# A change to a kernel

A Trainium2 kernel in raw Bass for eight cores. Each change is traced through the code before it is run; then its result is given, and at the end why.

## The inputs

From the reference program:

~~~python
kernel_name = 'mk_flamingo_gated_d1_seqx_r8_2c33f2'
~~~

The reference program's inputs, by name, type and shape, before any split over the cores:

~~~text
x: float32 [128, 64, 128]
ctx_1024: float32 [128, 64, 128]
mask_BxS2_ff1: float32 [128, 64]
g_xattn: float32 [1]
g_ffn: float32 [1]
L0_xattn_wq: float32 [128, 128]
L0_xattn_bq: float32 [128]
L0_xattn_wk: float32 [128, 128]
L0_xattn_bk: float32 [128]
L0_xattn_wv: float32 [128, 128]
L0_xattn_bv: float32 [128]
L0_ffn_gate_w: float32 [16, 128]
L0_ffn_expert_bias: float32 [16]
L0_ffn_w1: float32 [16, 128, 128]
L0_ffn_w2: float32 [16, 128, 128]
L0_ffn_w3: float32 [16, 128, 128]
L0_ffn_sw1: float32 [128, 128]
L0_ffn_sw2: float32 [128, 128]
L0_ffn_sw3: float32 [128, 128]
~~~

## The kernel

This version passes the check below. Parts that the changes do not touch are left out, as marked.

~~~python
from contextlib import ExitStack
import numpy as np
import concourse.bass as bass
from concourse import mybir
F32 = mybir.dt.float32
F32R = mybir.dt.float32r
F16 = mybir.dt.float16
U32 = mybir.dt.uint32
ALU = mybir.AluOpType
ACT = mybir.ActivationFunctionType
AX_X = mybir.AxisListType.X
CORES = 8
BATCH_ALL, SEQ, DIM = 128, 64, 128
HEADS, DH = 16, 8
EXPERTS, TOP_K = 16, 4
BATCH = BATCH_ALL // CORES
TOKENS = BATCH * SEQ
TILES = TOKENS // 128
QT = 256
QB, QTILES = QT // SEQ, QT // 128
QUARTERS = TOKENS // QT
PROJ = ((0, 1), (1, 2), (2, 4))
CHUNKS = ((0, 2), (2, 4))
GROUPS, GH = 4, 4
PAIRS = HEADS // 2
TERMS = 3
SROWS = TERMS * 32 + 2
KROWS = SROWS + 2
VCOLS = 2 * DH + 1
STEPS = EXPERTS + 1
RING = 4
GATE_GROUPS = ((0, 1), (1, 3), (3, 7), (7, 11), (11, EXPERTS))
WARM = 7
SHIFT = 16.0
SHIFT_PAIR = float(np.full(2, SHIFT, np.float16).view(np.float32)[0])
SCALE = float(1.0 / np.sqrt(DH))
EPS = 1e-5
NEVER = 1e30
PIECES = ((0, 3), (3, 8), (8, 13), (13, STEPS))
PACK_A = {"wk3": GROUPS * 96, "bk3": GROUPS, "ident": 128}
PACK_B = {"wq3": GROUPS * 96, "wv": DIM, "bq3": GROUPS, "head": GH, "tanh_in": 2, "bv": DIM, "ebias": EXPERTS,
          "ids": EXPERTS, "gateT": EXPERTS, "wq": DIM, "wk": DIM, "bq": 1, "bk": 1}
def attend(q, fill):
    def ahead(step, quarter, *batches):
        if quarter >= QUARTERS:
            return []
        return [(step, quarter * QB + b) for b in batches] if batches else [(step, quarter)]
    n = 2 * QTILES * q
    early = q > 0
    third = ahead("scores", q + 1, 2) + ahead("max", q + 1, 2)
    fourth = ahead("scores", q + 1, 3) + ahead("max", q + 1, 3)
    slots = [[("st", n), ("st", n + 1)],
             [("st", n + 2)] + ahead("scores", q + 1, 0, 1) if q == 1 else third + [("st", n + 2)],
             ([("st", n + 3)] + third + fourth if q == 1 else fourth + [("st", n + 3)]) + ahead("neg", q + 1) + [("pv", n)],
             ahead("maxT", q + 1) + (ahead("diag", q + 2) if early else []),
             [("pv", n + 1), ("norm", 2 * q)],
             [("pv", n + 2)] + (ahead("scores", q + 2, 0) if early else []),
             [("pv", n + 3)] + (ahead("scores", q + 2, 1) if early else ahead("diag", q + 2)) +
             ([("norm", 2 * q + 1)] if q + 1 < QUARTERS else []),
             ahead("max", q + 2, 0, 1)]
    if q == 0:
        slots[2:4] = [fourth + [("st", n + 3)] + ahead("neg", q + 1), ahead("maxT", q + 1) + [("pv", n)]]
    if q == CHUNKS[0][1]:
        slots[1:4] = [third + fourth + ahead("neg", q + 1), [("st", n + 2)] + ahead("maxT", q + 1) + [("st", n + 3)], [("pv", n)]]
        slots[5:] = []
    return [step for i, slot in enumerate(slots) for step in slot + fill.get(i, [])]
def schedule():
    s = [("ln1_stats", 0), ("ln1_scale", 0), ("k_fast", 0), ("xT", 0), ("ln1_stats", 1), ("q_fast", 0), ("diag", 0)]
    s += [("q_slow", 1), ("k_slow", 1), ("q_rest", 1), ("k_rest", 1), ("q_stack", 1), ("k_stack", 1), ("scores", 0)]
    s += [("scores", 1), ("w_high", 0), ("max", 0), ("max", 1), ("scores", 2), ("scores", 3)]
    s += [("w_high", 1), ("w_high", 2), ("k_slow", 2), ("max", 2), ("max", 3)]
    s += [("neg", 0), ("maxT", 0), ("w_rest", 0), ("ln1_scale", 1), ("k_rest", 2), ("small", 0), ("v", 0), ("v_sum", 0), ("xT", 1)]
    s += [("q_slow", 2), ("v_split", 0), ("diag", 1), ("q_rest", 2)]
    s += attend(0, {0: [("scores", 4), ("scores", 5), ("max", 4), ("max", 5)],
                    3: [("q_stack", 2), ("k_stack", 2), ("v", 1), ("v_sum", 1)], 5: [("v_split", 1)], 6: [("w2_load", 0), ("w_rest", 1)]})
    s += attend(1, {0: [("w_rest", 2)], 2: [("v", 2)], 3: [("v_sum", 2), ("w2_high", 0), ("v_split", 2), ("ln2_stats", 0), ("w2_high", 1),
                                       ("w2_high", 2)]})
    s += attend(2, {1: [("ln2_stats", 1), ("w2_rest", 0), ("w2_rest", 1), ("w2_rest", 2)],
                    2: [("ln2_scale", 0), ("ln2_scale", 1)],
                    3: [("x2T", 0), ("x2T", 1), ("x2_rest", 0), ("x2_rest", 1)]})
    s += attend(3, {0: [("logits", 0)] + [("router", 0, part) for part in range(6)], 1: [("pv", 10), ("pv", 11)],
                    2: [("w_high", 3), ("gexp", 0), ("silu_table", 0), ("up", 0, 0), ("router", 0, 6), ("router", 0, 7)],
                    3: [("norm", 5), ("up", 0, 1), ("gateT", 0)], 5: [("up", 1, 0)]})
    table = {(0, 0): [("w_rest", 3)], (0, 1): [("w2_high", 3), ("norm", TILES - 1), ("ln2_stats", 2)],
             (0, 2): [("ln2_scale", 2), ("ln2_stats", 3)], (0, 3): [("ln2_scale", 3), ("w2_rest", 3)],
             (0, 4): [("x2T", 2)], (0, 5): [("x2_rest", 2), ("x2T", 3)], (0, 6): [("x2_rest", 3)],
             (0, 8): [("logits", 1), ("router", 1, 0), ("router", 1, 1)], (0, 9): [("router", 1, 2), ("router", 1, 3)],
             (0, 10): [("router", 1, 4)], (0, 11): [("router", 1, 5)],
             (0, 12): [("gexp", 1), ("router", 1, 6), ("router", 1, 7)], (0, 15): [("gateT", 1)],
             (1, 4): [("y", 0)], (1, 6): [("out", 0)]}
    for c in range(len(CHUNKS)):
        for step in range(STEPS):
            s += table.get((c, step), []) + [("ffn", c, step)]
    return s + [("downs", 1), ("y", 1), ("out", 1)]
def after(eng, sem, count):
    if count > 0:
        eng.wait_ge(sem, count)
def build(nc, x, ctxT, mask, pack_a, pack_b, w1T, w2T, w3T, out):
    with ExitStack() as ctx:
        def sb(name, shape, dt=F32):
            return ctx.enter_context(nc.sbuf_tensor(name, shape, dt))
        def sem(name):
            return ctx.enter_context(nc.semaphore(name))
        def sems(name, n):
            return [sem(f"{name}{i}") for i in range(n)]
        x_t = x.rearrange("b s d -> (b s) d").rearrange("(t p) d -> p t d", p=128)
        out_t = out.rearrange("b s d -> (b s) d").rearrange("(t p) d -> p t d", p=128)
        mask_scr = nc.dram_tensor("mask_scr", [2, TOKENS], F16, kind="Internal").ap()
        q_scr, k_scr = (nc.dram_tensor(n, [128, 2, TOKENS], F16, kind="Internal").ap() for n in ("q_scr", "k_scr"))
        gate_scr = nc.dram_tensor("gate_scr", [EXPERTS, TOKENS], F32, kind="Internal").ap()
        pack_a_s, pack_b_s = sb("pack_a_s", list(pack_a.shape)), sb("pack_b_s", list(pack_b.shape))
        const = {}
        for pack, widths in ((pack_a_s, PACK_A), (pack_b_s, PACK_B)):
            at = 0
            for name, width in widths.items():
                const[name] = pack[:, at:at + width]
                at += width
        wk3, bk3, ident = (const[n] for n in PACK_A)
        wq3, wv, bq3, head, tanh_in, bv, ebias, ids, gateT, wq, wk, bq, bk = (const[n] for n in PACK_B)
        id16 = sb("id16", [128, 128], F16)
        tanh_s, bv_s = sb("tanh_s", [128, 2]), sb("bv_s", [128, DIM])
        mask_s = sb("mask_s", [BATCH, SEQ])
        mask_h, mask_l = sb("mask_h", [BATCH, SEQ], F16), sb("mask_l", [BATCH, SEQ], F16)
# ... lines 124 to 129 left out
        att, x2, out_s = x1, xn, x_s
# ... lines 131 to 133 left out
        ctx_s, xnT = sb("ctx_s", [128, TOKENS]), sb("xnT", [128, TOKENS])
        LATE = TOKENS - QT * PROJ[0][1]
# ... lines 136 to 149 left out
        lg, biased, chosen, masked, shifted, gexp, gate = (
            sb(n, [128, TILES, EXPERTS]) for n in ("lg", "biased", "chosen", "masked", "shifted", "gexp", "gate"))
        top8, top8_at = sb("top8", [128, TILES, 8]), sb("top8_at", [128, TILES, 8], U32)
        top_at = sb("top_at", [128, TILES, 8])
        hit = sb("hit", [128, TOP_K, TILES, EXPERTS])
        top, gsum, ginv = (sb(n, [128, TILES]) for n in ("top", "gsum", "ginv"))
        gateTr = xnT[0:EXPERTS, :]
        CH = QT * max(b - a for a, b in CHUNKS)
        gated_hid = prob[2:4]
        silu, hid = ([m[:, 2 * i:2 * i + 2, :].rearrange("p r n -> p (r n)").bitcast(F32) for i in range(2)]
                          for m in (probs_l, probs_h))
        u_h, u_l = ([sb(f"{n}{i}", [128, CH], F32R) for i in range(3)] for n in ("u_h", "u_l"))
        gate_b = sb("gate_b", [128, EXPERTS, CH])
        STAGED = 3 * STEPS * 128
        staged = gate_b.rearrange("p e t -> p (e t)")[:, EXPERTS * CH - STAGED:]
        w1_in, w3_in, w2_in = (staged[:, i * STEPS * 128:(i + 1) * STEPS * 128].rearrange("p (e i) -> p e i", i=128)
                               for i in range(3))
        yT = v_s.rearrange("p t d -> p (t d)")[:, 0:CH]
        bank = [ctx.enter_context(nc.psum_tensor(f"bank{i}", [128, 512], F32)) for i in range(8)]
        H1, H3, Y, O, W, M = (0, 1), (2, 4), (3, 5), 4, (5, 6), 7
        K_BANKS = (0, 1, 2, 3)
        Q_BANKS = (4, 5, 6, 0)
        KEY_BANKS = (None, 7, 4)
        V_BANKS = (3, 2, 2)
        X2_BANKS = (2, 7, 5, 6)
        OUT_BANKS = (6, 7)
        def out_bank(t):
            return Y[0] if t % 2 else O
        d_pack_a, d_pack_b, d_mask, d_mask_scr, d_mask_k = (
            sem(n) for n in ("d_pack_a", "d_pack_b", "d_mask", "d_mask_scr", "d_mask_k"))
        d_x, d_ctx, d_out = sems("d_x", len(CHUNKS)), sems("d_ctx", len(PROJ)), sem("d_out")
        d_w1, d_w3, d_w2 = sems("d_w1_", len(PIECES)), sems("d_w3_", len(PIECES)), sem("d_w2")
        d_q_scr, d_q, d_k_scr, d_k = sem("d_q_scr"), sem("d_q"), sem("d_k_scr"), sem("d_k")
        d_max, d_scr = sems("d_max", QUARTERS), sem("d_scr")
        d_gate = sems("d_gate", len(GATE_GROUPS))
        c_tanh, c_mask, c_id16, c_gate, c_bv = (
            sem(f"c_{n}") for n in ("tanh", "mask", "id16", "gate", "bv"))
        z_stack, z_v, z_ones = sem("z_stack"), sem("z_v"), sem("z_ones")
        w_hi, w_lo, w2_hi, w2_lo = (sem(n) for n in ("w_hi", "w_lo", "w2_hi", "w2_lo"))
        ln_stats, ln_mv, ln_ve, ln_rs, ln_neg, ln_shift, ln1_xn, ln2_x2 = (
# ... lines 190 to 192 left out
        k3_mm, k3_hi, k3_lo, q3_mm, q3_hi, q3_lo = (
            sem(n) for n in ("k3_mm", "k3_hi", "k3_lo", "q3_mm", "q3_hi", "q3_lo"))
        q_mm, q_hi, q_lo, k_mm, k_hi, k_lo = (sem(n) for n in ("q_mm", "q_hi", "q_lo", "k_mm", "k_hi", "k_lo"))
# ... lines 196 to 199 left out
            sem(f"a_{n}") for n in ("st_mm", "p_exp", "p_lo", "pv_mm", "o_inv", "o_norm", "x1_add"))
        x2_t, x2_hi, x2_lo, lg_mm, r_chain, r_exp, g_done, g_t, g_c = (
            sem(f"r_{n}") for n in ("x2_t", "x2_hi", "x2_lo", "lg_mm", "chain", "exp", "done", "g_t", "g_c"))
        h1_mm, h3_mm, f_silu, f_hid, f_gated, f_uh, f_ul, w2_mm = (
            sem(f"f_{n}") for n in ("h1_mm", "h3_mm", "silu", "hid", "gated", "uh", "ul", "w2_mm"))
        y_c, y_t, y_out = sem("t_y_c"), sem("t_y_t"), sem("t_y_out")
        STACK = TERMS * 16
        LAST = STEPS * len(CHUNKS) - 1
        ROUTER, ROUTER_EXP = 13, 11
        def tiles(part):
            return range(part[0] * QTILES, part[1] * QTILES)
        def tile_slice(part):
            return slice(part[0] * QTILES, part[1] * QTILES)
        def cols(part):
            return slice(part[0] * QT, part[1] * QT)
        def width(part):
            return QT * (part[1] - part[0])
        def late(part):
            return slice(cols(part).start - width(PROJ[0]), cols(part).stop - width(PROJ[0]))
        def proj_of(q):
            return next(i for i, (a, b) in enumerate(PROJ) if a <= q < b)
        def chunk_of(q):
            return next(i for i, (a, b) in enumerate(CHUNKS) if a <= q < b)
        def expert(f):
            c, s = divmod(f, STEPS)
            return s - 1 if c == 0 else (s + 1) % STEPS - 1
        def gated_ready(eng, f):
            if expert(f) < 0:
                eng.wait_ge(f_hid, f + 1)
            else:
                eng.wait_ge(f_gated, gated(f + 1))
        def probs_done(eng, f):
            if f < 2:
                eng.wait_ge(pv_mm, 2 * TILES - RING + 2 * f + 2)
                eng.wait_ge(p_lo, 2 * TILES - 1 + f)
        def gated(f):
            return sum(expert(i) >= 0 for i in range(f))
        def v_view(m, t, b):
            return m[64 * b:64 * b + 64, t, :, b * VCOLS:b * VCOLS + 2 * DH]
        def v_rows(t, b):
            return v_s[64 * b:64 * b + 64, t, :].rearrange("p t (a d) -> p t a d", a=PAIRS)
        def half_tiles(c, half):
            a = CHUNKS[c][0] * QTILES + half * QTILES
            return slice(a, a + QTILES)
        def diag_slot(q):
            return slice(q % 2 * QB, q % 2 * QB + QB)
        def stack_batches(q):
            return q_stack[0:SROWS, :, q * QT:(q + 1) * QT].rearrange("r g (b n) -> r b g n", n=SEQ)
        def spread_maxima(eng, q):
            eng.wait_ge(m_c, q + 1)
            eng.dma_start(
                q_diag[SROWS:KROWS, diag_slot(q), :, :, :].rearrange("h b g (a j) s -> h (b g a) (j s)", j=2),
                maxT_s[:, q, :]).then_inc(d_max[q], 16)
        block = ctx.enter_context(nc.Block())
        @block.sync
        def _(sp):
            def load_x(i):
                sp.dma_start(x_s[:, tile_slice(CHUNKS[i]), :], x_t[:, tile_slice(CHUNKS[i]), :]).then_inc(d_x[i], 16)
            def load_ctx(i):
                sp.dma_start(ctx_s[:, cols(PROJ[i])], ctxT[:, cols(PROJ[i])]).then_inc(d_ctx[i], 16)
            def load_weights(n):
                a, b = PIECES[n]
                for w_in, w, landed in ((w1_in, w1T, d_w1[n]), (w3_in, w3T, d_w3[n])):
                    sp.dma_start(w_in[:, a:b, :], w.rearrange("p (e i) -> p e i", i=128)[:, a:b, :]).then_inc(landed, 16)
# ... lines 264 to 280 left out
            for step, n, *more in schedule():
# ... lines 282 to 286 left out
                if step in ("q_stack", "k_stack"):
# ... lines 288 to 292 left out
                    for r, part in enumerate(terms):
                        sp.dma_start(stack[32 * r:32 * r + 32, :, at],
                                     scr[:, part, at].rearrange("(g p) n -> p g n", p=32)).then_inc(landed, 16)
                if step == "maxT" and n > 1:
                    spread_maxima(sp, n)
                if step == "w2_load":
                    sp.wait_ge(d_max[1], 16)
                    sp.dma_start(w2_in[:, :, :], w2T.rearrange("p (e i) -> p e i", i=128)).then_inc(d_w2, 16)
                if step == "gateT":
                    at = cols(CHUNKS[n])
                    sp.wait_ge(g_c, n + 1)
                    sp.dma_start(gate_scr[:, at], gateTr[:, at]).then_inc(d_scr, 16)
                    sp.wait_ge(d_scr, 16 * (n + 1))
                    for experts, landed in zip(GATE_GROUPS, d_gate):
                        group = slice(*experts)
                        if n == 0 and group.stop * CH > EXPERTS * CH - STAGED:
                            sp.wait_ge(w_lo, 2 * len(PIECES))
                            if group.stop * CH > EXPERTS * CH - STAGED // 3:
                                sp.wait_ge(w2_lo, len(PIECES))
                        if n > 0:
                            sp.wait_ge(f_gated, EXPERTS * (n - 1) + group.stop)
                        sp.dma_start(gate_b[:, group, :], gate_scr[group, at].partition_broadcast(128)).then_inc(landed, 16)
                if step == "out":
                    for half in range(2):
                        at = half_tiles(n, half)
                        sp.wait_ge(y_out, 2 * n + half + 1)
                        sp.dma_start(out_t[:, at, :], out_s[:, at, :]).then_inc(d_out, 16)
            sp.wait_ge(d_out, 2 * 16 * len(CHUNKS))
        @block.tensor
        def _(pe):
            frees = {}
            def take(i, semaphore, count):
                if i in frees:
                    pe.wait_ge(*frees[i])
                frees[i] = (semaphore, count)
                return bank[i]
            def down(f):
                c, s = divmod(f, STEPS)
                w = expert(f) + 1
                if s == 0:
                    take(Y[c], y_c, 2 * c + 2)
                if c == 0 and w in [a for a, _ in PIECES]:
                    pe.wait_ge(w2_lo, [a for a, _ in PIECES].index(w) + 1)
                pe.wait_ge(f_uh, f + 1)
                pe.matmul(bank[Y[c]][:, 0:CH], w2_h[:, w, :], u_h[f % 3][:, :], start=(s == 0), stop=False)
                pe.matmul(bank[Y[c]][:, 0:CH], w2_l[:, w, :], u_h[f % 3][:, :], start=False, stop=False)
                pe.wait_ge(f_ul, f + 1)
                pe.matmul(bank[Y[c]][:, 0:CH], w2_h[:, w, :], u_l[f % 3][:, :], start=False,
                          stop=(s == STEPS - 1)).then_inc(w2_mm, 1)
            taken = []
            def up(f, which):
                c, w = f // STEPS, expert(f) + 1
                at = cols(CHUNKS[c])
                if which == 0:
                    pe.wait_ge(x2_lo, CHUNKS[c][1])
                    if c == 0 and w in [a for a, _ in PIECES]:
                        pe.wait_ge(w_lo, 2 * [a for a, _ in PIECES].index(w) + 2)
                    dst, hi, lo, done = take(H1[f % 2], f_silu, f + 1), w1_h, w1_l, h1_mm
                else:
                    dst, hi, lo, done = take(H3[f % 2], f_hid, f + 1), w3_h, w3_l, h3_mm
                pe.matmul(dst[:, :], hi[:, w, :], x2_h[:, at], start=True, stop=False)
                pe.matmul(dst[:, :], lo[:, w, :], x2_h[:, at], start=False, stop=False)
                pe.matmul(dst[:, :], hi[:, w, :], x2_l[:, at], start=False, stop=True).then_inc(done, 1)
            pe.wait_ge(z_v, 1)
            for _ in range(WARM):
                pe.matmul(bank[M][:, :], v_l[:, 0, 0:4, :].rearrange("p a c -> p (a c)")[:, 0:128],
                          v_l.rearrange("p t a c -> p (t a c)")[:, 0:512], start=True, stop=True)
            for step, n, *more in schedule():
# ... lines 361 to 457 left out
                    last.then_inc(lg_mm, 1)
                if step == "gateT":
                    pe.wait_ge(g_done, n + 1)
                    dst = take(M, g_c, n + 1)
                    for i, t in enumerate(tiles(CHUNKS[n])):
                        last = pe.transpose(dst[0:EXPERTS, i * 128:(i + 1) * 128], gate[:, t, :], ident)
                    last.then_inc(g_t, 1)
                if step == "ffn":
                    s, = more
# ... lines 467 to 470 left out
                        down(f - 3)
                    if (f, 1) not in taken:
                        up(f, 1)
                if step == "up":
                    up(n, more[0])
                    taken.append((n, more[0]))
                if step == "downs":
                    for f in range(LAST - 3, LAST + 1):
                        down(f)
                if step == "out":
                    for half, i in enumerate(OUT_BANKS):
                        pe.wait_ge(y_c, 2 * n + half + 1)
                        dst = take(i, y_out, 2 * n + half + 1)
                        for j in range(QTILES):
                            t = half * QTILES + j
                            last = pe.transpose(dst[:, j * 128:(j + 1) * 128], yT[:, t * 128:(t + 1) * 128], ident)
                        last.then_inc(y_t, 1)
        @block.scalar
        def _(act):
# ... lines 490 to 493 left out
            def round_u(f):
                gated_ready(act, f)
                after(act, w2_mm, f - 2)
                act.activation(u_h[f % 3][:, :], gated_hid[f % 2][:, :], ACT.Copy).then_inc(f_uh, 1)
            for step, n, *more in schedule():
# ... lines 499 to 514 left out
                if step == "q_fast":
                    act.wait_ge(d_pack_b, 16)
                    for g in range(GROUPS):
                        act.wait_ge(q3_mm, g + 1)
                        act.activation(q_stack[0:96, g, cols(PROJ[0])], bank[Q_BANKS[g]][0:96, 0:width(PROJ[0])],
                                       ACT.Identity, bias=bq3[0:96, g:g + 1]).then_inc(q3_hi, 1)
                    act.activation(tanh_s[:, :], tanh_in, ACT.Tanh).then_inc(c_tanh, 1)
                if step == "w_high":
                    at = slice(*PIECES[n])
                    for w_in, hi, landed in ((w1_in, w1_h, d_w1[n]), (w3_in, w3_h, d_w3[n])):
                        act.wait_ge(landed, 16)
                        act.activation(hi[:, at, :], w_in[:, at, :], ACT.Copy).then_inc(w_hi, 1)
                if step == "w2_high":
                    at = slice(*PIECES[n])
# ... lines 529 to 554 left out
                if step == "x2T":
                    act.wait_ge(x2_t, n + 1)
                    act.activation(x2_h[:, n * QT:(n + 1) * QT], bank[X2_BANKS[n]][:, 0:QT], ACT.Copy).then_inc(x2_hi, 1)
                if step == "gexp":
                    at = tile_slice(CHUNKS[n])
                    act.wait_ge(r_chain, ROUTER * n + ROUTER_EXP)
                    act.activation(gexp[:, at, :], shifted[:, at, :], ACT.Silu if n else ACT.Exp).then_inc(r_exp, 1)
                if step == "gateT":
                    act.wait_ge(g_t, n + 1)
                    act.wait_ge(q3_lo, GROUPS)
                    act.wait_ge(q_mm, len(PROJ) - 1)
                    act.activation(gateTr[:, cols(CHUNKS[n])], bank[M][0:EXPERTS, 0:CH], ACT.Copy).then_inc(g_c, 1)
                if step == "ffn":
                    f = STEPS * n + more[0]
                    probs_done(act, f)
                    act.wait_ge(h1_mm, f + 1)
                    after(act, f_hid, f - 1)
                    act.activation(silu[f % 2][:, :], bank[H1[f % 2]][:, :], ACT.Silu).then_inc(f_silu, 1)
                    if f > 0:
                        round_u(f - 1)
# ... lines 575 to 587 left out
        def _(dve):
# ... lines 589 to 604 left out
            def normalise(part):
                dve.wait_ge(ln_rs, n_ln[0])
                for t in tiles(part):
                    last = dve.tensor_scalar(xn[:, t, :], x_s[:, t, :], mv[:, 0, t, 0:1], rs[:, 0, t:t + 1],
                                             ALU.subtract, ALU.mult)
                last.then_inc(ln1_xn, 1)
            n_chain = [0]
            def router(c, part):
                ts, nt = tile_slice(CHUNKS[c]), len(tiles(CHUNKS[c]))
                def link(ins):
                    ins.then_inc(r_chain, 1)
                    n_chain[0] += 1
                    dve.wait_ge(r_chain, n_chain[0])
                def over_tokens(a):
                    return a.unsqueeze(1).to_broadcast([128, nt, EXPERTS])
                def over_experts(a):
                    return a.unsqueeze(2).to_broadcast([128, nt, EXPERTS])
# ... lines 622 to 658 left out
                elif part == 7:
                    link(dve.tensor_reduce(gsum[:, ts], gexp[:, ts, :], AX_X, ALU.add))
                    link(dve.reciprocal(ginv[:, ts], gsum[:, ts]))
                    dve.tensor_tensor(gate[:, ts, :], gexp[:, ts, :], over_experts(ginv[:, ts]), ALU.mult).then_inc(g_done, 1)
            def rest_u(f):
                dve.wait_ge(f_uh, f + 1)
                dve.tensor_tensor(u_l[f % 3][:, :], gated_hid[f % 2][:, :], u_h[f % 3][:, :].bitcast(F32),
                                  ALU.subtract).then_inc(f_ul, 1)
            for step, n, *more in schedule():
                if step == "k_fast":
                    dve.wait_ge(d_mask, 16)
                    dve.tensor_scalar(mask_s[:, :], mask_s[:, :], -1.0, 10000.0 / SCALE / SHIFT, ALU.add,
                                      ALU.mult).then_inc(c_mask, 1)
                    dve.wait_ge(c_mask, 1)
                    dve.tensor_copy(mask_h[:, :], mask_s[:, :]).then_inc(c_mask, 1)
                    dve.wait_ge(c_mask, 2)
# ... lines 675 to 772 left out
                if step == "ffn":
                    s, = more
                    f = STEPS * n + s
                    probs_done(dve, f)
                    dve.wait_ge(h3_mm, f + 1)
                    dve.wait_ge(f_silu, f + 1)
                    if expert(f) < 0:
                        after(dve, f_ul, f - 1)
                        dst = gated_hid[f % 2]
                    else:
                        after(dve, f_gated, gated(f - 1))
                        dst = hid[f % 2]
                    dve.tensor_tensor(dst[:, :], silu[f % 2][:, :], bank[H3[f % 2]][:, :], ALU.mult).then_inc(f_hid, 1)
                    if f > 0:
                        rest_u(f - 1)
                if step == "downs":
                    rest_u(LAST)
                if step == "out":
                    for half, i in enumerate(OUT_BANKS):
                        at = half_tiles(n, half)
                        dve.wait_ge(y_t, 2 * n + half + 1)
                        dve.tensor_tensor(out_s[:, at, :], bank[i][:, 0:QT].rearrange("p (t d) -> p t d", d=DIM),
                                          x1[:, at, :], ALU.add).then_inc(y_out, 1)
        @block.gpsimd
        def _(pool):
            for m in (v_l, v_h):
                pool.memset(m.rearrange("p t a c -> p (t a c)").bitcast(F32), 0.0).then_inc(z_v, 1)
            pool.memset(mhalf[:, :], -0.5).then_inc(z_half, 1)
            pool.wait_ge(z_half, 1)
            for i, m in enumerate((q_stack, k_stack)):
                pool.memset(m[TERMS * 32:KROWS, :, :].rearrange("r g t -> r (g t)").bitcast(F32),
                            SHIFT_PAIR).then_inc(z_stack, 1)
                pool.wait_ge(z_stack, i + 1)
            n_ln = [0]
            def inverse_deviation(which, part):
                ts = tile_slice(part)
                n_ln[0] += 1
                pool.wait_ge(ln_ve, n_ln[0])
                pool.tensor_tensor(rs[:, which, ts], ve[:, which, ts], mhalf[:, 0:len(tiles(part))],
                                   ALU.pow).then_inc(ln_rs, 1)
            for step, n, *more in schedule():
                if step == "ln1_stats":
                    inverse_deviation(0, CHUNKS[n])
                if step == "ln2_stats":
                    inverse_deviation(1, (n, n + 1))
                    ts = tile_slice((n, n + 1))
                    pool.wait_ge(ln_rs, n_ln[0])
                    pool.wait_ge(ln_neg, n + 1)
                    pool.tensor_tensor(shift[:, ts], neg_mean[:, ts], rs[:, 1, ts], ALU.mult).then_inc(ln_shift, 1)
                if step == "xT" and n == 0:
                    pool.wait_ge(d_pack_a, 16)
                    pool.tensor_copy(id16[:, :], ident).then_inc(c_id16, 1)
                if step == "v_split":
                    at = tile_slice(PROJ[n])
                    pool.wait_ge(v_hi, n + 1)
                    for b in range(2):
                        pool.tensor_tensor(v_view(v_l, at, b), v_rows(at, b), v_view(v_h, at, b),
                                           ALU.subtract).then_inc(v_lo, 1)
                        pool.wait_ge(v_lo, 2 * n + b + 1)
                if step == "w_rest":
                    at = slice(*PIECES[n])
                    for i, (w_in, hi, lo) in enumerate(((w1_in, w1_h, w1_l), (w3_in, w3_h, w3_l))):
                        pool.wait_ge(w_hi, 2 * n + i + 1)
                        pool.tensor_tensor(lo[:, at, :], w_in[:, at, :], hi[:, at, :].bitcast(F32),
                                           ALU.subtract).then_inc(w_lo, 1)
                if step == "st":
                    pool.wait_ge(p_exp, n + 1)
                    after(pool, pv_mm, n + 1 - RING)
                    pool.tensor_tensor(prob_l[n % RING][:, :], prob[n % RING][:, :], prob_h[n % RING][:, :],
                                       ALU.subtract).then_inc(p_lo, 1)
                if step == "norm":
                    pool.wait_ge(o_norm, n + 1)
                    pool.tensor_tensor(x1[:, n, :], x_s[:, n, :], att[:, n, :], ALU.add).then_inc(x1_add, 1)
                if step == "ffn" and expert(STEPS * n + more[0]) >= 0:
                    f = STEPS * n + more[0]
                    e = expert(f)
                    for experts, landed in zip(GATE_GROUPS, d_gate):
                        if e == experts[0]:
                            pool.wait_ge(landed, 16 * (n + 1))
                    probs_done(pool, f)
                    pool.wait_ge(f_hid, f + 1)
                    after(pool, f_ul, f - 1)
                    pool.tensor_tensor(gated_hid[f % 2][:, :], hid[f % 2][:, :], gate_b[:, e, :], ALU.mult).then_inc(f_gated, 1)
def kernel(x, ctx_1024, mask_BxS2_ff1, g_xattn, g_ffn, L0_xattn_wq, L0_xattn_bq, L0_xattn_wk, L0_xattn_bk,
           L0_xattn_wv, L0_xattn_bv, L0_ffn_gate_w, L0_ffn_expert_bias, L0_ffn_w1, L0_ffn_w2, L0_ffn_w3,
           L0_ffn_sw1, L0_ffn_sw2, L0_ffn_sw3):
    import concourse.bacc as bacc
    from concourse.bass_utils import run_bass_kernel_spmd
    def turned(w, shared_w):
        w = np.concatenate([np.asarray(shared_w)[None], np.asarray(w)], 0)
        return w.transpose(2, 0, 1).reshape(w.shape[2], -1)
    def threefold(a):
        a = np.asarray(a).reshape(-1, GROUPS, 1, 32)
        return np.broadcast_to(a, (a.shape[0], GROUPS, TERMS, 32)).reshape(a.shape[0], -1)
    def spread(a):
        a = np.asarray(a).reshape(1, -1)
        return np.broadcast_to(a, (128, a.shape[1]))
    def padded(a):
        return np.concatenate([a, np.zeros((128 - a.shape[0], a.shape[1]), np.float32)], 0)
    rows = np.arange(SROWS)
    head_rows = np.where(rows[:, None] < 32 * TERMS, rows[:, None] % 32 // DH == np.arange(GH), True)
    parts = {
        "ident": np.eye(128, dtype=np.float32),
        "wk3": threefold(np.asarray(L0_xattn_wk).T), "wq3": threefold(np.asarray(L0_xattn_wq).T),
        "bk3": padded(threefold(np.asarray(L0_xattn_bk)[None]).reshape(GROUPS, -1).T),
        "bq3": padded(threefold(np.asarray(L0_xattn_bq)[None]).reshape(GROUPS, -1).T),
        "wq": np.asarray(L0_xattn_wq).T, "wk": np.asarray(L0_xattn_wk).T, "wv": np.asarray(L0_xattn_wv).T,
        "bq": np.asarray(L0_xattn_bq).reshape(DIM, 1), "bk": np.asarray(L0_xattn_bk).reshape(DIM, 1),
        "bv": spread(L0_xattn_bv), "ebias": spread(L0_ffn_expert_bias),
        "tanh_in": np.concatenate([spread(g_xattn), spread(g_ffn)], 1),
        "head": padded(head_rows.astype(np.float32)), "ids": spread(np.arange(EXPERTS, dtype=np.float32)),
        "gateT": np.asarray(L0_ffn_gate_w).T,
    }
    shared = {
        "pack_a": np.concatenate([parts[n] for n in PACK_A], 1),
        "pack_b": np.concatenate([parts[n] for n in PACK_B], 1),
        "w1T": turned(L0_ffn_w1, L0_ffn_sw1), "w2T": turned(L0_ffn_w2, L0_ffn_sw2),
        "w3T": turned(L0_ffn_w3, L0_ffn_sw3),
    }
    x, ctx_1024, mask = (np.asarray(a) for a in (x, ctx_1024, mask_BxS2_ff1))
    feeds = []
    for c in range(CORES):
        mine = slice(c * BATCH, (c + 1) * BATCH)
        own = {"x": x[mine], "ctxT": ctx_1024[mine].reshape(TOKENS, DIM).T, "mask": mask[mine]}
        feeds.append({name: np.ascontiguousarray(a) for name, a in {**own, **shared}.items()})
    nc = bacc.Bacc("TRN2", target_bir_lowering=False, num_devices=1)
    args = {name: nc.dram_tensor(f"in_{name}", a.shape, mybir.dt.from_np(a.dtype), kind="ExternalInput").ap()
            for name, a in feeds[0].items()}
    out = nc.dram_tensor("out_dram", (BATCH, SEQ, DIM), F32, kind="ExternalOutput").ap()
    build(nc, out=out, **args)
    arrays = [{f"in_{name}": a for name, a in f.items()} for f in feeds]
    r = run_bass_kernel_spmd(nc, arrays, core_ids=list(range(CORES)))
    return np.concatenate([r.results[c]["out_dram"] for c in range(CORES)], axis=0)
~~~

## The check

Each version is built for the chip and then run in the instruction-level simulator with its race detector on. The run must end, and the outputs must be finite and agree with the reference within bounds. A version can fail by a data race, a semaphore race, a deadlock, NaN or inf, wrong values, a read of memory that it has not written, or a refusal by the build. The simulator fills memory that was never written with NaN and refuses most reads of bytes that still belong to an earlier tile. The race detector takes semaphore waits and drains, with what follows from them, as order. Queue order serves between TensorE's matmuls and transposes, except in the row-tile case below; on another engine it does not order a compute instruction's write after an earlier compute instruction's read, whatever the distance. It also counts as data races, when nothing orders them, two engines on one PSUM bank and 32-partition quadrant, reads included; two matmuls from different row tiles of one tiling mode into one bank and quadrant; and two Pool instructions in which different Q7 cores both read or both write the same 16 partitions, the cores being counted from each operand's start partition. A wait on an engine's compute instruction covers its earlier compute instructions. Most reads of SBUF or PSUM bytes last written under another tensor's name are refused, padding included.

## Change 1, to the kernel above

~~~diff
--- before.py
+++ after.py
@@ -5,6 +5,7 @@
 F32 = mybir.dt.float32
 F32R = mybir.dt.float32r
 F16 = mybir.dt.float16
+BF16 = mybir.dt.bfloat16
 U32 = mybir.dt.uint32
 ALU = mybir.AluOpType
 ACT = mybir.ActivationFunctionType
@@ -29,7 +30,7 @@
 VCOLS = 2 * DH + 1
 STEPS = EXPERTS + 1
 RING = 4
-GATE_GROUPS = ((0, 1), (1, 3), (3, 7), (7, 11), (11, EXPERTS))
+GROWS = 3 * EXPERTS
 WARM = 7
 SHIFT = 16.0
 SHIFT_PAIR = float(np.full(2, SHIFT, np.float16).view(np.float32)[0])
@@ -39,7 +40,7 @@
 PIECES = ((0, 3), (3, 8), (8, 13), (13, STEPS))
 PACK_A = {"wk3": GROUPS * 96, "bk3": GROUPS, "ident": 128}
 PACK_B = {"wq3": GROUPS * 96, "wv": DIM, "bq3": GROUPS, "head": GH, "tanh_in": 2, "bv": DIM, "ebias": EXPERTS,
-          "ids": EXPERTS, "gateT": EXPERTS, "wq": DIM, "wk": DIM, "bq": 1, "bk": 1}
+          "ids": EXPERTS, "pick": EXPERTS, "gateT": EXPERTS, "wq": DIM, "wk": DIM, "bq": 1, "bk": 1}
 def attend(q, fill):
     def ahead(step, quarter, *batches):
         if quarter >= QUARTERS:
@@ -107,7 +108,6 @@
         out_t = out.rearrange("b s d -> (b s) d").rearrange("(t p) d -> p t d", p=128)
         mask_scr = nc.dram_tensor("mask_scr", [2, TOKENS], F16, kind="Internal").ap()
         q_scr, k_scr = (nc.dram_tensor(n, [128, 2, TOKENS], F16, kind="Internal").ap() for n in ("q_scr", "k_scr"))
-        gate_scr = nc.dram_tensor("gate_scr", [EXPERTS, TOKENS], F32, kind="Internal").ap()
         pack_a_s, pack_b_s = sb("pack_a_s", list(pack_a.shape)), sb("pack_b_s", list(pack_b.shape))
         const = {}
         for pack, widths in ((pack_a_s, PACK_A), (pack_b_s, PACK_B)):
@@ -116,8 +116,8 @@
                 const[name] = pack[:, at:at + width]
                 at += width
         wk3, bk3, ident = (const[n] for n in PACK_A)
-        wq3, wv, bq3, head, tanh_in, bv, ebias, ids, gateT, wq, wk, bq, bk = (const[n] for n in PACK_B)
-        id16 = sb("id16", [128, 128], F16)
+        wq3, wv, bq3, head, tanh_in, bv, ebias, ids, pick, gateT, wq, wk, bq, bk = (const[n] for n in PACK_B)
+        id16, idb = sb("id16", [128, 128], F16), sb("idb", [128, 128], BF16)
         tanh_s, bv_s = sb("tanh_s", [128, 2]), sb("bv_s", [128, DIM])
         mask_s = sb("mask_s", [BATCH, SEQ])
         mask_h, mask_l = sb("mask_h", [BATCH, SEQ], F16), sb("mask_l", [BATCH, SEQ], F16)
@@ -153,17 +153,15 @@
         top_at = sb("top_at", [128, TILES, 8])
         hit = sb("hit", [128, TOP_K, TILES, EXPERTS])
         top, gsum, ginv = (sb(n, [128, TILES]) for n in ("top", "gsum", "ginv"))
-        gateTr = xnT[0:EXPERTS, :]
+        gate3 = sb("gate3", [128, TILES, 3, EXPERTS], BF16)
+        gate3T = sb("gate3T", [GROWS, TOKENS], BF16)
+        rows_of = sb("rows_of", [GROWS, EXPERTS, 128], BF16)
         CH = QT * max(b - a for a, b in CHUNKS)
         gated_hid = prob[2:4]
         silu, hid = ([m[:, 2 * i:2 * i + 2, :].rearrange("p r n -> p (r n)").bitcast(F32) for i in range(2)]
                           for m in (probs_l, probs_h))
         u_h, u_l = ([sb(f"{n}{i}", [128, CH], F32R) for i in range(3)] for n in ("u_h", "u_l"))
-        gate_b = sb("gate_b", [128, EXPERTS, CH])
-        STAGED = 3 * STEPS * 128
-        staged = gate_b.rearrange("p e t -> p (e t)")[:, EXPERTS * CH - STAGED:]
-        w1_in, w3_in, w2_in = (staged[:, i * STEPS * 128:(i + 1) * STEPS * 128].rearrange("p (e i) -> p e i", i=128)
-                               for i in range(3))
+        w1_in, w3_in, w2_in = (sb(n, [128, STEPS, 128]) for n in ("w1_in", "w3_in", "w2_in"))
         yT = v_s.rearrange("p t d -> p (t d)")[:, 0:CH]
         bank = [ctx.enter_context(nc.psum_tensor(f"bank{i}", [128, 512], F32)) for i in range(8)]
         H1, H3, Y, O, W, M = (0, 1), (2, 4), (3, 5), 4, (5, 6), 7
@@ -171,8 +169,9 @@
         Q_BANKS = (4, 5, 6, 0)
         KEY_BANKS = (None, 7, 4)
         V_BANKS = (3, 2, 2)
-        X2_BANKS = (2, 7, 5, 6)
-        OUT_BANKS = (6, 7)
+        X2_BANKS = (2, 7, 7, 7)
+        G_BANKS, FREE_Y = ((6, 5), (6, 3)), 6
+        OUT_BANKS = ((7, 7), (0, 1))
         def out_bank(t):
             return Y[0] if t % 2 else O
         d_pack_a, d_pack_b, d_mask, d_mask_scr, d_mask_k = (
@@ -180,10 +179,9 @@
         d_x, d_ctx, d_out = sems("d_x", len(CHUNKS)), sems("d_ctx", len(PROJ)), sem("d_out")
         d_w1, d_w3, d_w2 = sems("d_w1_", len(PIECES)), sems("d_w3_", len(PIECES)), sem("d_w2")
         d_q_scr, d_q, d_k_scr, d_k = sem("d_q_scr"), sem("d_q"), sem("d_k_scr"), sem("d_k")
-        d_max, d_scr = sems("d_max", QUARTERS), sem("d_scr")
-        d_gate = sems("d_gate", len(GATE_GROUPS))
-        c_tanh, c_mask, c_id16, c_gate, c_bv = (
-            sem(f"c_{n}") for n in ("tanh", "mask", "id16", "gate", "bv"))
+        d_max = sems("d_max", QUARTERS)
+        c_tanh, c_mask, c_id16, c_idb, c_rows, c_gate, c_bv = (
+            sem(f"c_{n}") for n in ("tanh", "mask", "id16", "idb", "rows", "gate", "bv"))
         z_stack, z_v, z_ones = sem("z_stack"), sem("z_v"), sem("z_ones")
         w_hi, w_lo, w2_hi, w2_lo = (sem(n) for n in ("w_hi", "w_lo", "w2_hi", "w2_lo"))
         ln_stats, ln_mv, ln_ve, ln_rs, ln_neg, ln_shift, ln1_xn, ln2_x2 = (
@@ -200,12 +198,12 @@
             sem(f"a_{n}") for n in ("st_mm", "p_exp", "p_lo", "pv_mm", "o_inv", "o_norm", "x1_add"))
         x2_t, x2_hi, x2_lo, lg_mm, r_chain, r_exp, g_done, g_t, g_c = (
             sem(f"r_{n}") for n in ("x2_t", "x2_hi", "x2_lo", "lg_mm", "chain", "exp", "done", "g_t", "g_c"))
-        h1_mm, h3_mm, f_silu, f_hid, f_gated, f_uh, f_ul, w2_mm = (
-            sem(f"f_{n}") for n in ("h1_mm", "h3_mm", "silu", "hid", "gated", "uh", "ul", "w2_mm"))
+        h1_mm, h3_mm, g_mm, f_silu, f_hid, f_gated, f_uh, f_ul, w2_mm = (
+            sem(f"f_{n}") for n in ("h1_mm", "h3_mm", "g_mm", "silu", "hid", "gated", "uh", "ul", "w2_mm"))
         y_c, y_t, y_out = sem("t_y_c"), sem("t_y_t"), sem("t_y_out")
         STACK = TERMS * 16
         LAST = STEPS * len(CHUNKS) - 1
-        ROUTER, ROUTER_EXP = 13, 11
+        ROUTER, ROUTER_EXP = 17, 11
         def tiles(part):
             return range(part[0] * QTILES, part[1] * QTILES)
         def tile_slice(part):
@@ -232,6 +230,9 @@
             if f < 2:
                 eng.wait_ge(pv_mm, 2 * TILES - RING + 2 * f + 2)
                 eng.wait_ge(p_lo, 2 * TILES - 1 + f)
+        def gate_bank(f):
+            c, e = f // STEPS, expert(f)
+            return G_BANKS[c][e % 2 if c == 0 or e >= FREE_Y else 0]
         def gated(f):
             return sum(expert(i) >= 0 for i in range(f))
         def v_view(m, t, b):
@@ -298,20 +299,6 @@
                 if step == "w2_load":
                     sp.wait_ge(d_max[1], 16)
                     sp.dma_start(w2_in[:, :, :], w2T.rearrange("p (e i) -> p e i", i=128)).then_inc(d_w2, 16)
-                if step == "gateT":
-                    at = cols(CHUNKS[n])
-                    sp.wait_ge(g_c, n + 1)
-                    sp.dma_start(gate_scr[:, at], gateTr[:, at]).then_inc(d_scr, 16)
-                    sp.wait_ge(d_scr, 16 * (n + 1))
-                    for experts, landed in zip(GATE_GROUPS, d_gate):
-                        group = slice(*experts)
-                        if n == 0 and group.stop * CH > EXPERTS * CH - STAGED:
-                            sp.wait_ge(w_lo, 2 * len(PIECES))
-                            if group.stop * CH > EXPERTS * CH - STAGED // 3:
-                                sp.wait_ge(w2_lo, len(PIECES))
-                        if n > 0:
-                            sp.wait_ge(f_gated, EXPERTS * (n - 1) + group.stop)
-                        sp.dma_start(gate_b[:, group, :], gate_scr[group, at].partition_broadcast(128)).then_inc(landed, 16)
                 if step == "out":
                     for half in range(2):
                         at = half_tiles(n, half)
@@ -353,6 +340,14 @@
                 pe.matmul(dst[:, :], hi[:, w, :], x2_h[:, at], start=True, stop=False)
                 pe.matmul(dst[:, :], lo[:, w, :], x2_h[:, at], start=False, stop=False)
                 pe.matmul(dst[:, :], hi[:, w, :], x2_l[:, at], start=False, stop=True).then_inc(done, 1)
+            def gate_rows(f):
+                c, e = f // STEPS, expert(f)
+                if e < 0:
+                    return
+                pe.wait_ge(g_c, c + 1)
+                pe.wait_ge(c_rows, 1)
+                dst = take(gate_bank(f), f_gated, gated(f + 1))
+                pe.matmul(dst[:, :], rows_of[:, e, :], gate3T[:, cols(CHUNKS[c])], start=True, stop=True).then_inc(g_mm, 1)
             pe.wait_ge(z_v, 1)
             for _ in range(WARM):
                 pe.matmul(bank[M][:, :], v_l[:, 0, 0:4, :].rearrange("p a c -> p (a c)")[:, 0:128],
@@ -458,9 +453,11 @@
                     last.then_inc(lg_mm, 1)
                 if step == "gateT":
                     pe.wait_ge(g_done, n + 1)
+                    pe.wait_ge(c_idb, 1)
                     dst = take(M, g_c, n + 1)
                     for i, t in enumerate(tiles(CHUNKS[n])):
-                        last = pe.transpose(dst[0:EXPERTS, i * 128:(i + 1) * 128], gate[:, t, :], ident)
+                        last = pe.transpose(dst[0:GROWS, :].bitcast(BF16)[:, i * 128:(i + 1) * 128],
+                                            gate3[:, t, :, :].rearrange("p r e -> p (r e)"), idb[:, :])
                     last.then_inc(g_t, 1)
                 if step == "ffn":
                     s, = more
@@ -471,6 +468,7 @@
                         down(f - 3)
                     if (f, 1) not in taken:
                         up(f, 1)
+                    gate_rows(f)
                 if step == "up":
                     up(n, more[0])
                     taken.append((n, more[0]))
@@ -478,12 +476,13 @@
                     for f in range(LAST - 3, LAST + 1):
                         down(f)
                 if step == "out":
-                    for half, i in enumerate(OUT_BANKS):
+                    for half, i in enumerate(OUT_BANKS[n]):
                         pe.wait_ge(y_c, 2 * n + half + 1)
-                        dst = take(i, y_out, 2 * n + half + 1)
+                        if half == 0 or i != OUT_BANKS[n][0]:
+                            take(i, y_out, 2 * n + 2)
                         for j in range(QTILES):
                             t = half * QTILES + j
-                            last = pe.transpose(dst[:, j * 128:(j + 1) * 128], yT[:, t * 128:(t + 1) * 128], ident)
+                            last = pe.transpose(bank[i][:, t * 128:(t + 1) * 128], yT[:, t * 128:(t + 1) * 128], ident)
                         last.then_inc(y_t, 1)
         @block.scalar
         def _(act):
@@ -519,6 +518,8 @@
                         act.activation(q_stack[0:96, g, cols(PROJ[0])], bank[Q_BANKS[g]][0:96, 0:width(PROJ[0])],
                                        ACT.Identity, bias=bq3[0:96, g:g + 1]).then_inc(q3_hi, 1)
                     act.activation(tanh_s[:, :], tanh_in, ACT.Tanh).then_inc(c_tanh, 1)
+                    act.activation(rows_of[:, :, :], pick[0:GROWS, :].unsqueeze(2).to_broadcast([GROWS, EXPERTS, 128]),
+                                   ACT.Copy).then_inc(c_rows, 1)
                 if step == "w_high":
                     at = slice(*PIECES[n])
                     for w_in, hi, landed in ((w1_in, w1_h, d_w1[n]), (w3_in, w3_h, d_w3[n])):
@@ -561,9 +562,8 @@
                     act.activation(gexp[:, at, :], shifted[:, at, :], ACT.Silu if n else ACT.Exp).then_inc(r_exp, 1)
                 if step == "gateT":
                     act.wait_ge(g_t, n + 1)
-                    act.wait_ge(q3_lo, GROUPS)
-                    act.wait_ge(q_mm, len(PROJ) - 1)
-                    act.activation(gateTr[:, cols(CHUNKS[n])], bank[M][0:EXPERTS, 0:CH], ACT.Copy).then_inc(g_c, 1)
+                    act.activation(gate3T[:, cols(CHUNKS[n])], bank[M][0:GROWS, :].bitcast(BF16)[:, 0:CH],
+                                   ACT.Copy).then_inc(g_c, 1)
                 if step == "ffn":
                     f = STEPS * n + more[0]
                     probs_done(act, f)
@@ -659,11 +659,14 @@
                 elif part == 7:
                     link(dve.tensor_reduce(gsum[:, ts], gexp[:, ts, :], AX_X, ALU.add))
                     link(dve.reciprocal(ginv[:, ts], gsum[:, ts]))
-                    dve.tensor_tensor(gate[:, ts, :], gexp[:, ts, :], over_experts(ginv[:, ts]), ALU.mult).then_inc(g_done, 1)
-            def rest_u(f):
-                dve.wait_ge(f_uh, f + 1)
-                dve.tensor_tensor(u_l[f % 3][:, :], gated_hid[f % 2][:, :], u_h[f % 3][:, :].bitcast(F32),
-                                  ALU.subtract).then_inc(f_ul, 1)
+                    link(dve.tensor_tensor(gate[:, ts, :], gexp[:, ts, :], over_experts(ginv[:, ts]), ALU.mult))
+                    for r in range(2):
+                        link(dve.tensor_copy(gate3[:, ts, r, :], gate[:, ts, :]))
+                        left = dve.tensor_tensor(gate[:, ts, :] if r == 0 else gate3[:, ts, 2, :],
+                                                 gate[:, ts, :], gate3[:, ts, r, :], ALU.subtract)
+                        if r == 0:
+                            link(left)
+                    left.then_inc(g_done, 1)
             for step, n, *more in schedule():
                 if step == "k_fast":
                     dve.wait_ge(d_mask, 16)
@@ -778,20 +781,21 @@
                     dve.wait_ge(f_silu, f + 1)
                     if expert(f) < 0:
                         after(dve, f_ul, f - 1)
-                        dst = gated_hid[f % 2]
+                        dve.tensor_tensor(gated_hid[f % 2][:, :], silu[f % 2][:, :], bank[H3[f % 2]][:, :],
+                                          ALU.mult).then_inc(f_hid, 1)
                     else:
-                        after(dve, f_gated, gated(f - 1))
-                        dst = hid[f % 2]
-                    dve.tensor_tensor(dst[:, :], silu[f % 2][:, :], bank[H3[f % 2]][:, :], ALU.mult).then_inc(f_hid, 1)
-                    if f > 0:
-                        rest_u(f - 1)
-                if step == "downs":
-                    rest_u(LAST)
+                        dve.tensor_tensor(hid[f % 2][:, :], silu[f % 2][:, :], bank[H3[f % 2]][:, :],
+                                          ALU.mult).then_inc(f_hid, 1)
+                        dve.wait_ge(f_hid, f + 1)
+                        dve.wait_ge(g_mm, gated(f + 1))
+                        after(dve, f_ul, f - 1)
+                        dve.tensor_tensor(gated_hid[f % 2][:, :], hid[f % 2][:, :], bank[gate_bank(f)][:, :],
+                                          ALU.mult).then_inc(f_gated, 1)
                 if step == "out":
-                    for half, i in enumerate(OUT_BANKS):
+                    for half, i in enumerate(OUT_BANKS[n]):
                         at = half_tiles(n, half)
                         dve.wait_ge(y_t, 2 * n + half + 1)
-                        dve.tensor_tensor(out_s[:, at, :], bank[i][:, 0:QT].rearrange("p (t d) -> p t d", d=DIM),
+                        dve.tensor_tensor(out_s[:, at, :], bank[i][:, half * QT:(half + 1) * QT].rearrange("p (t d) -> p t d", d=DIM),
                                           x1[:, at, :], ALU.add).then_inc(y_out, 1)
         @block.gpsimd
         def _(pool):
@@ -810,6 +814,11 @@
                 pool.wait_ge(ln_ve, n_ln[0])
                 pool.tensor_tensor(rs[:, which, ts], ve[:, which, ts], mhalf[:, 0:len(tiles(part))],
                                    ALU.pow).then_inc(ln_rs, 1)
+            def rest_u(f):
+                pool.wait_ge(f_uh, f + 1)
+                after(pool, w2_mm, f - 2)
+                pool.tensor_tensor(u_l[f % 3][:, :], gated_hid[f % 2][:, :], u_h[f % 3][:, :].bitcast(F32),
+                                   ALU.subtract).then_inc(f_ul, 1)
             for step, n, *more in schedule():
                 if step == "ln1_stats":
                     inverse_deviation(0, CHUNKS[n])
@@ -822,6 +831,7 @@
                 if step == "xT" and n == 0:
                     pool.wait_ge(d_pack_a, 16)
                     pool.tensor_copy(id16[:, :], ident).then_inc(c_id16, 1)
+                    pool.tensor_copy(idb[:, :], ident).then_inc(c_idb, 1)
                 if step == "v_split":
                     at = tile_slice(PROJ[n])
                     pool.wait_ge(v_hi, n + 1)
@@ -843,16 +853,10 @@
                 if step == "norm":
                     pool.wait_ge(o_norm, n + 1)
                     pool.tensor_tensor(x1[:, n, :], x_s[:, n, :], att[:, n, :], ALU.add).then_inc(x1_add, 1)
-                if step == "ffn" and expert(STEPS * n + more[0]) >= 0:
-                    f = STEPS * n + more[0]
-                    e = expert(f)
-                    for experts, landed in zip(GATE_GROUPS, d_gate):
-                        if e == experts[0]:
-                            pool.wait_ge(landed, 16 * (n + 1))
-                    probs_done(pool, f)
-                    pool.wait_ge(f_hid, f + 1)
-                    after(pool, f_ul, f - 1)
-                    pool.tensor_tensor(gated_hid[f % 2][:, :], hid[f % 2][:, :], gate_b[:, e, :], ALU.mult).then_inc(f_gated, 1)
+                if step == "ffn" and STEPS * n + more[0] > 0:
+                    rest_u(STEPS * n + more[0] - 1)
+                if step == "downs":
+                    rest_u(LAST)
 def kernel(x, ctx_1024, mask_BxS2_ff1, g_xattn, g_ffn, L0_xattn_wq, L0_xattn_bq, L0_xattn_wk, L0_xattn_bk,
            L0_xattn_wv, L0_xattn_bv, L0_ffn_gate_w, L0_ffn_expert_bias, L0_ffn_w1, L0_ffn_w2, L0_ffn_w3,
            L0_ffn_sw1, L0_ffn_sw2, L0_ffn_sw3):
@@ -881,6 +885,7 @@
         "bv": spread(L0_xattn_bv), "ebias": spread(L0_ffn_expert_bias),
         "tanh_in": np.concatenate([spread(g_xattn), spread(g_ffn)], 1),
         "head": padded(head_rows.astype(np.float32)), "ids": spread(np.arange(EXPERTS, dtype=np.float32)),
+        "pick": padded((np.arange(GROWS)[:, None] % EXPERTS == np.arange(EXPERTS)).astype(np.float32)),
         "gateT": np.asarray(L0_ffn_gate_w).T,
     }
     shared = {
~~~

### Trace

1. The hunks in the diff's order.
 - Constants: `BF16`, `GROWS` = 48 replaces `GATE_GROUPS`, and `PACK_B` gains `pick`.
 - `gate_scr` (DRAM) goes; `idb` is added; `gateTr` gives way to `gate3`, `gate3T`, `rows_of`.
 - `gate_b` with its staged views goes; `w1_in`, `w3_in`, `w2_in` become tensors of their own.
 - Banks: `X2_BANKS` (2, 7, 7, 7), `G_BANKS` ((6, 5), (6, 3)), `OUT_BANKS` ((7, 7), (0, 1)).
 - Semaphores: `d_scr` and `d_gate` go; `c_idb`, `c_rows`, `g_mm` come; `ROUTER` is 17; `gate_bank` is added.
 - SP loses the gate DMAs and their waits on `g_c`, `w_lo`, `w2_lo`, `f_gated`.
 - PE: `gate_rows`, a bf16 `gateT`, and a new `out` loop with column offsets and a conditional `take`.
 - ACT: `rows_of` fill, and a bf16 `gateT` copy without the `q3_lo` and `q_mm` waits.
 - DVE: three-way gate split, gate multiply taken over, `rest_u` given up, `out` columns changed.
 - Pool: `idb` copy, `rest_u` instead of the gate multiply.
 - Host: `pick`.

2. Space. Removed: `gate_b`, 16·512·4 = 32768 B per partition. Added: three staging tensors 3·17·128·4 = 26112, `gate3` 768, `gate3T` 2048, `rows_of` 4096, `idb` 256, `pick` 64, together 33344. Growth is 576 B; the total cannot be formed because allocations are left out.

3. Does the router count still close? Part 7 had two links. It now has those, one for the gate multiply, and in the `r` loop a copy and a subtract for r = 0 and a copy for r = 1: six in all. 13 + 4 = 17 = `ROUTER`. `left.then_inc(g_done, 1)` fires once per chunk. The in-place subtract into `gate[:, ts, :]` follows a link that waits for the copy. Closed by `link(left)` and the final increment.

4. Are the new operands legal? `gate3[:, t]` flattens to [128, 48] bf16, and `idb` is [128, 128] bf16. The transpose output is `dst[0:48, :].bitcast(BF16)`, columns 0 to 511, unit step and even runs. The Trainium skill on PSUM says a transpose writes the input dtype, and such runs land at their own addresses. ACT then reads bf16 from PSUM, where reads of any dtype are allowed. The gate matmul has K = 48, M = 128, N = 512 fp32, which is exactly one bank. The DVE multiply has one PSUM input, `bank[gate_bank(f)]`, and one SBUF input. Pool's `rest_u` touches SBUF only.

5. First writers. `idb` is written by Pool, and PE waits for `c_idb`. `rows_of` is written by ACT after `d_pack_b`, and PE waits for `c_rows`. `pick` covers all 128 partitions through `padded`, and rows 0 to 47 are read. `gate3T` for a chunk is covered by `pe.wait_ge(g_c, c + 1)`. The removed `q3_lo` and `q_mm` waits guarded `xnT`, which `gateT` no longer writes. The removed staging waits guarded an alias that no longer exists.

6. Does losing `after(dve, f_gated, gated(f - 1))` leave a write-after-read on `hid[f % 2]`? At f = 3, `hid[1]` is rewritten; its old reader is the gate multiply of f = 1. At f = 2 DVE waited `f_hid` ≥ 3, raised by the product of f = 2, which was issued after that multiply. A wait on an engine's compute instruction covers its earlier compute instructions. The same holds at f = 18 (the wait at f = 17 covers f = 16) and at f = 32. The shared expert at f = 33 writes `gated_hid[1]` after `f_ul` ≥ 32, which covers `rest_u(31)`, itself behind `f_uh` ≥ 32. Closed.

7. `u_l` on Pool: at f = 3 `u_l[0]` is rewritten after `w2_mm` ≥ 1, that is `down(0)`. At f = 33 it needs `w2_mm` ≥ 31, `down(30)`. `gated_hid[0]` and `[1]` alias `prob[2:4]`; DVE keeps `probs_done` for f = 0 and 1. Closed.

8. Gate banks. Chunk 0: f = 1 uses bank 6, f = 2 bank 5, f = 16 (e = 15) bank 5 with free count 16. Chunk 1: f = 17 to 22 use bank 6 alone; f = 24 (e = 7) takes bank 3, where `frees[3]` is (`y_c`, 2), set by `down(0)`. `y` 0 stands at (1, 4), before it. `down(17)` takes bank 5 behind `f_gated` ≥ 16. `take` covers each handover.

9. Can these waits form a cycle? At f = 18 `gate_rows` waits for `f_gated` ≥ 17, DVE's step 17. That needs `g_mm` 17, `h3_mm` 18 and `f_ul` ≥ 16, which is `rest_u(15)` on Pool at step 16. All the PE work behind these was issued earlier. `down(f - 3)` needs `rest_u(f - 3)` from Pool's step f - 2. No cycle appears in the printed lines; the `y`, `x2T` and `logits` bodies are left out.

10. The `out` step, n = 0: `OUT_BANKS[0]` is (7, 7). Half 0 on PE: wait `y_c` ≥ 1, `take(7, y_out, 2)`, transposes for t = 0 and 1 into `bank[7][:, 0:256]`, then `last.then_inc(y_t, 1)`, so `y_t` = 1. Half 1: wait `y_c` ≥ 2; the condition `half == 0 or i != OUT_BANKS[n][0]` is false, so there is no `take`; transposes for t = 2 and 3 go into `bank[7][:, 256:512]`, and `y_t` becomes 2.

11. DVE at the same step: half 0 runs `dve.wait_ge(y_t, 1)` and then reads `bank[7][:, 0:256]` on all 128 partitions. Is that read ordered with PE's half 1? PE waits only for `y_c` ≥ 2, which counts copies out of the Y bank. Neither `y_out` 1 nor any other increment after DVE's read is awaited by PE before t = 2. DVE's first read does not wait for `y_t` = 2. The `y` copies are left out; both halves stand in step `y` 0, before `out` 0, so `y_c` 2 likely does not follow this read.

12. Do the disjoint columns help? The Trainium skill on PSUM says a TensorE write and a VectorE read in one bank and quadrant collide even at different addresses. Bank 7, four quadrants, PE write against DVE read, with no order in either direction. The check counts that as a data race. The old banks 6 and 7 kept the halves apart.

13. For n = 1 the banks are 0 and 1: half 0 uses bank 0 columns 0:256, half 1 bank 1 columns 256:512. `take` runs for each, and the DVE slices match. That chunk is clean.

14. Weighing: the gate path, the split, the buffer reuse and the counts close. Chunk 0's `out` leaves two engines unordered on bank 7, and that follows on every schedule, if the left-out `y` copies do not wait for `out` 0. The forecast is a PSUM bank conflict between the second pair of output transposes and DVE's first residual add.

Verdict before the run: it fails with a data race (chance of passing: 4 in 100).

### Result

The version failed with a data race.

~~~text
PsumBankConflict: PSUM bank conflict (core 0): DVE READ(bank7) and the earlier PE WRITE(bank7) both use PSUM bank 7, partitions 0-31, and nothing orders them: the earlier instruction is PE instruction #679 and engine DVE is only synchronized with PE instructions through #677.
Prior Instruction I-1217 :  PE Matmult out=[dt.float32@bank7_set+384:[[512, 128], [1, 128]]] in=[dt.float32@pack_a_s_set+388:[[516, 128], [1, 128]], dt.float32@v_s_set+384:[[1024, 128], [1, 128]]] start_tensor_calc=True stop_tensor_calc=True is_transpose=True tile_size=(128, 128) tile_position=(0, 0)  update:S[t_y_t]++1
Current Instruction I-2379 : DVE TensorTensor wait:S[t_y_t]>=1 out=[dt.float32@x_s_set:[[1024, 128], [1, 256]]] in=[dt.float32@bank7_set:[[512, 128], [1, 256]], dt.float32@x1_set:[[1024, 128], [1, 256]]] op=AluOpType.add  update:S[t_y_out]++1
~~~

## Trying a fix

Steps 10 to 12 found this fault. DVE's I-2379 waits `t_y_t` >= 1, which covers PE through #677, while I-1217, #679, writes `bank7` at +384, the t = 3 transpose. DVE must wait for both increments wherever `OUT_BANKS[n]` repeats a bank; a PE wait would only serialise the halves.

~~~diff
--- before.py
+++ after.py
@@ -795,5 +795,5 @@
                     for half, i in enumerate(OUT_BANKS[n]):
                         at = half_tiles(n, half)
-                        dve.wait_ge(y_t, 2 * n + half + 1)
+                        dve.wait_ge(y_t, 2 * n + max(half + 1, OUT_BANKS[n].count(i)))
                         dve.tensor_tensor(out_s[:, at, :], bank[i][:, half * QT:(half + 1) * QT].rearrange("p (t d) -> p t d", d=DIM),
                                           x1[:, at, :], ALU.add).then_inc(y_out, 1)
~~~

For n = 0 the count of bank 7 is 2, so both residual adds follow all four transposes. For n = 1 the counts stay 3 and 4. PE's second half needs only `y_c` 2, which does not depend on `out` 0, and its `take` asks nothing of these adds, so no cycle forms. The remaining risk is a second fault in left-out lines or in the space total, which the build has evidently accepted. Chance of passing: 86 in 100.

The patched version passed the check.

The pass confirms that chunk 0's adds now follow all its transposes, though the patched version was not run on a chip. It cures the fault and gives up the overlap of the first add with the second pair of transposes. "DVE must wait for both increments" is too strong: a PE wait on `y_out` 1 before half 1 would also cure it. "its `take`" is wrong at n = 0, where half 1 has none. That `y_c` 2 needs nothing of `out` 0 rests on left-out lines.

## Why change 1 failed

The deciding rule is in the Trainium skill on PSUM: two engines conflict by bank and 32-partition quadrant, whatever the columns. Before the change each half had its own bank, and each bank's next `take` waited for the `y_out` count of its last reader. On a chip, overlapping accesses would do harm: the page measures an error status and wrong read data.

The trace in hindsight. The forecast was right, and steps 10 to 12 decided it. Step 14's "second pair of output transposes" includes t = 3. Step 9 claims no more than the printed lines show, and names some of the bodies that are left out. The first result settled bank 7. The patched version keeps the gate path and ran to its end clean, which bears out the closings of steps 6 to 9 under the check.

To carry over. When two engines' work on separate column ranges is packed into one PSUM bank and quadrant, check that the second range's writer waits for the first range's reader, or that the reader waits for both writes, because the conflict goes by bank and quadrant.
